# Two-layer graph neural network with edge gathers and message scatter-adds

A Trainium2 kernel in raw Bass, and a series of changes to it. Each change is traced through the code, then its result is given.

The kernel normalises the node features, runs two small perceptrons over 25 blocks of nodes, and then passes messages over `G` groups of 512 edges in two layers. The sync engine loads edge data, GpSimd gathers node rows and scatter-adds merged messages into DRAM tables, the tensor engine transposes and multiplies into eight PSUM banks, and the scalar and vector engines evaluate activations and elementwise steps. Each engine runs its own stream; `for_all` peels the first two steps and the last one and loops over the rest with buffers chosen by the parity `b`. Counted semaphores order all of it: each producer adds a fixed amount per step, and each consumer waits for a count computed from the step number. `by_kind` waits for `flag_ready`, reads `flag_i`, and picks a fast path with a 64-row window or a general path.

## The inputs

The reference program's inputs, by name, type and shape:

~~~text
x: float32 [12500, 32]
src: int32 [200000]
dst: int32 [200000]
edge_attr_32: float32 [200000, 32]
edge_attr_4: float32 [200000, 4]
edge_attr_8: float32 [200000, 8]
L0_gnn_W1a: float32 [32, 128]
L0_gnn_b1a: float32 [128]
L0_gnn_W2a: float32 [128, 32]
L0_gnn_b2a: float32 [32]
L0_gnn_W1b: float32 [32, 128]
L0_gnn_b1b: float32 [128]
L0_gnn_W2b: float32 [128, 32]
L0_gnn_b2b: float32 [32]
L1_gnn_fc_w1: float32 [8, 256]
L1_gnn_fc_w2: float32 [256, 256]
~~~

## The kernel

This version passes the check below. Parts that the changes do not touch are left out, as marked.

~~~python
from contextlib import ExitStack
import numpy as np
import concourse.bass as bass
from concourse import mybir
F32 = mybir.dt.float32
BF16 = mybir.dt.bfloat16
I32 = mybir.dt.int32
ALU = mybir.AluOpType
ACT = mybir.ActivationFunctionType
AX = mybir.AxisListType.X
P = 128
T = 4
GROUP = P * T
WINDOW = 64
TABLES = T
SLOTS = 6
SHIFT = 1000.0
def gnn_kernel(nc, x, src, dst, edge32, edge4, edge8, w1a, b1a, w2a, b2a, w1b, b1b, w2b, b2b,
               fc1, fc2, out):
    N, D = x.shape
    E = src.shape[0]
    H = w1a.shape[1]
    NB = edge8.shape[1]
    HID = fc1.shape[1]
    WN = fc2.shape[1]
    U = 8
    VEC = 3
    D2 = 2 * D
    G = -(-E // GROUP)
    SEEN = (G * GROUP - E) // T
    assert G % 2 == 1 and (G * GROUP - E) % T == 0 and SEEN <= P
    NP = 125
    NC = N // NP
    NBLK, BLK = 25, 4
    MBLK, MB = 20, 5
    assert NP * NC == N and NBLK * BLK == NC and MBLK * MB == NC and BLK * D == P and D == 4 * U
    ROWS = N + P
    NPAD = N + WINDOW
    EPS = 1e-5
    EPS_DENOM = 1e-7
    KS = SLOTS * NB
    A_SCALAR = float(np.sqrt(1.0 / 128.0))
    A_VECTOR = float(np.sqrt(3.0 / 128.0))
    INV3 = float(1.0 / np.sqrt(3.0))
    COMMON = float(np.sqrt(2.0) / np.sqrt(HID) / np.sqrt(E / N))
    BLOCK_SCALE = [A_SCALAR * COMMON, A_SCALAR * INV3 * COMMON, A_VECTOR * INV3 * COMMON, A_VECTOR * INV3 * COMMON]
    W_LOADS = 2 * 4 + 2
    ROWQ = [min(P, G - q * P) for q in range(-(-G // P))]
    acc_tab = [nc.dram_tensor(f"acc_tab{j}", (ROWS, D2), F32).ap() for j in range(TABLES)]
    acc1_tab = nc.dram_tensor("acc1_tab", (ROWS, D), F32).ap()
    h2_tab = nc.dram_tensor("h2_tab", (NPAD, D), F32).ap()
    h1_tab = nc.dram_tensor("h1_tab", (N, D), F32).ap()
    est_tab = nc.dram_tensor("est_tab", (G, KS, GROUP), BF16).ap()
    def nodes(a):
        return a[0:N, :].rearrange("(p c) d -> p c d", c=NC)
    def edges(a, g):
        start = E - GROUP if isinstance(g, int) and g == G - 1 else g * GROUP
        if len(a.shape) == 1:
            return a[bass.ds(start, GROUP)].rearrange("(p j) -> p j", j=T)
        return a[bass.ds(start, GROUP), :].rearrange("(p j) d -> p j d", j=T)
    ctx = ExitStack()
    with ctx:
        def sb(name, shape, dt=F32):
            return ctx.enter_context(nc.sbuf_tensor(name, shape, dt))
        def sem(name):
            return ctx.enter_context(nc.semaphore(name))
        ident = sb("ident", [P, P])
        identb = sb("identb", [P, P], BF16)
        later = sb("later", [P, P])
        iota_w = sb("iota_w", [P, WINDOW])
        trash = sb("trash", [P, 1])
        ones = sb("ones", [P, 1])
        w1s = [sb(f"w1s{k}", [D, H]) for k in range(2)]
        b1s = [sb(f"b1s{k}", [P, 1]) for k in range(2)]
        w2s = [sb(f"w2s{k}", [P, D]) for k in range(2)]
        b2s = [sb(f"b2s{k}", [P, D]) for k in range(2)]
        fc1f = sb("fc1f", [NB, HID])
        fc1r = sb("fc1r", [NB, 2, HID])
        fc1p = sb("fc1p", [NB, 3, HID], BF16)
        fc1s = sb("fc1s", [KS, HID], BF16)
        fc2s = sb("fc2s", [P, 2, WN])
        local = sb("local", [P, G, T])
        key_all = [sb(f"key_all{s}", [P, G, T]) for s in range(2)]
        rows_l = sb("rows_l", [P, GROUP])
        base_i = sb("base_i", [1, G], I32)
        bound = sb("bound", [P, 2 * len(ROWQ)])
        outside = sb("outside", [P, 2 * len(ROWQ)])
        outside_sum = sb("outside_sum", [P, 1])
        flag_i = sb("flag_i", [1, 1], I32)
        sum_t = sb("sum_t", [P, NPAD])
        x_sb = sb("x_sb", [P, NC, D])
        h_sb = sb("h_sb", [P, NC, D])
        h1_sb = sb("h1_sb", [P, NC, D])
        work = sb("work", [P, NC, D2])
        flat = work[:, :, :].rearrange("p c d -> p (c d)")
        tmp_a = flat[:, 0:NC * D].rearrange("p (c d) -> p c d", d=D)
        tmp_b = flat[:, NC * D:].rearrange("p (c d) -> p c d", d=D)
        small = [sb(f"small{k}", [P, NC]) for k in range(3)]
        stage = [sb(f"stage{b}", [P, P]) for b in range(2)]
        mst = [sb(f"mst{b}", [D2, MB, NP]) for b in range(2)]
        hid = [[sb(f"hid{b}{c}", [P, GROUP]) for c in range(2)] for b in range(2)]
        hid_n = [[hid[b][k][:, 0:BLK * NP].rearrange("p (c n) -> p c n", c=BLK) for k in range(2)] for b in range(2)]
        tab_in = [sb(f"tab_in{b}", [P, TABLES, MB, D2]) for b in range(2)]
        tab_flat_in = [tab_in[b][:, :, :, :].rearrange("p j c d -> p (j c d)") for b in range(2)]
        rows_i = tab_flat_in[0][:, 0:2 * GROUP].bitcast(I32).rearrange("p (s e) -> p s e", s=2)
        rows_f = tab_flat_in[1][:, 0:2 * GROUP].rearrange("p (s e) -> p s e", s=2)
        node_t = [tab_flat_in[b][0:D, 0:BLK * NP] for b in range(2)]
        gidx = [[sb(f"gidx{b}{s}", [P, T], I32) for s in range(2)] for b in range(2)]
        key = [[sb(f"key{b}{s}", [P, T]) for s in range(2)] for b in range(2)]
        keym = [[sb(f"keym{b}{s}", [P, T]) for s in range(2)] for b in range(2)]
        same = [[sb(f"same{b}{s}", [P, T, P]) for s in range(2)] for b in range(2)]
        count = [[sb(f"count{b}{s}", [P, T]) for s in range(2)] for b in range(2)]
        sidx_f = [[sb(f"sidx_f{b}{s}", [P, T]) for s in range(2)] for b in range(2)]
        sidx = [[sb(f"sidx{b}{s}", [P, T], I32) for s in range(2)] for b in range(2)]
        merged = [[sb(f"merged{b}{s}", [P, T, D2]) for s in range(2)] for b in range(2)]
        onehot = [sb(f"onehot{b}", [P, T, WINDOW]) for b in range(2)]
        got = [[sb(f"got{b}{s}", [P, T, D]) for s in range(2)] for b in range(2)]
        ea32 = [sb(f"ea32{b}", [P, T, D]) for b in range(2)]
        ea8 = [sb(f"ea8{b}", [P, T, NB]) for b in range(2)]
        rest8 = [sb(f"rest8{b}", [P, T, NB]) for b in range(2)]
        parts8 = [sb(f"parts8{b}", [P, T, SLOTS, NB], BF16) for b in range(2)]
        onehot_t = [mst[b][0:WINDOW, :, :].rearrange("w c n -> w (c n)")[:, 0:T * P]
                    .rearrange("w (t e) -> w t e", t=T) for b in range(2)]
        win = [sb(f"win{b}", [WINDOW, D]) for b in range(2)]
        pay = [[sb(f"pay{b}{s}", [P, T, D2]) for s in range(2)] for b in range(2)]
        est = [sb(f"est{b}", [KS, GROUP], BF16) for b in range(2)]
        ea4 = [sb(f"ea4{b}", [P, T, 4]) for b in range(2)]
        zc = [sb(f"zc{b}", [P, T, 6 * U]) for b in range(2)]
        vv = [sb(f"vv{b}", [P, T, U, VEC]) for b in range(2)]
        prod = [sb(f"prod{h}", [P, 2, 6, U, U]) for h in range(2)]
        red = [sb(f"red{b}", [P, T, 6, U]) for b in range(2)]
        outer = [sb(f"outer{b}", [P, T, U, VEC]) for b in range(2)]
        mess = [sb(f"mess{b}", [P, T, D]) for b in range(2)]
        bank = [ctx.enter_context(nc.psum_tensor(f"bank{i}", [P, 512], F32)) for i in range(8)]
        in_loads = sem("in_loads")
        w_loads = sem("w_loads")
        c_pool = sem("c_pool")
        zeroed = sem("zeroed")
        tab_zero = sem("tab_zero")
        fc_parts = sem("fc_parts")
        fc_scaled = sem("fc_scaled")
        rows_ready = sem("rows_ready")
        rows_turned = sem("rows_turned")
        rows_kept = sem("rows_kept")
        base_turned = sem("base_turned")
        base_kept = sem("base_kept")
        outside_ready = sem("outside_ready")
        outside_counted = sem("outside_counted")
        chained = sem("chained")
        passed = {e.engine: sem(f"passed_{k}") for k, e in enumerate([nc.sync, nc.gpsimd, nc.tensor])}
        row_loads = sem("row_loads")
        fc_moved = sem("fc_moved")
        flag_ready = sem("flag_ready")
        variance_ready = sem("variance_ready")
        root_ready = sem("root_ready")
        h_ready = sem("h_ready")
        staged = sem("staged")
        turned = sem("turned")
        turned_kept = sem("turned_kept")
        hid_mm = sem("hid_mm")
        hid_kept = sem("hid_kept")
        out_mm = sem("out_mm")
# ... lines 163 to 221 left out
        l1_outer = sem("l1_outer")
        l1_mess = sem("l1_mess")
        l1_oh = sem("l1_oh")
        l1_win = sem("l1_win")
        l1_added = sem("l1_added")
        l1_key = sem("l1_key")
        l1_spread = sem("l1_spread")
        l1_same = sem("l1_same")
        l1_sidxf = sem("l1_sidxf")
        l1_sidx = sem("l1_sidx")
        l1_merge = sem("l1_merge")
        l1_merged = sem("l1_merged")
        edges1_pool = sem("edges1_pool")
        edges1_dve = sem("edges1_dve")
        def wait(eng, s, n):
            if not isinstance(n, int) or n > 0:
                eng.wait_ge(s, n)
        def stand(eng):
            eng.sem_inc(passed[eng.engine], 1)
        def for_all(eng, n, step):
            step(0, 0, 0)
            step(1, 0, 1)
            with eng.Fori(1, n // 2) as i:
                step(i * 2, i, 0)
                step(i * 2 + 1, i, 1)
            step(n - 1, (n - 1) // 2, 0)
        def by_kind(eng, fast, general):
            eng.wait_ge(flag_ready, 1)
            n_outside = eng.value_load(flag_i[0:1, 0:1], min_val=0, max_val=4 * P * len(ROWQ))
            with eng.If(n_outside > 0):
                general()
            with eng.Else():
                fast()
        block = ctx.enter_context(nc.Block())
        @block.sync
        def _(sp):
            sp.dma_start(x_sb[0:NP, :, :], nodes(x)).then_inc(in_loads, 16)
            for k, (w1, b1, w2, b2) in enumerate([(w1a, b1a, w2a, b2a), (w1b, b1b, w2b, b2b)]):
                sp.dma_start(w1s[k][:, :], w1).then_inc(w_loads, 16)
                sp.dma_start(b1s[k][:, :], b1.rearrange("(h a) -> h a", a=1)).then_inc(w_loads, 16)
                sp.dma_start(w2s[k][:, :], w2).then_inc(w_loads, 16)
                sp.dma_start(b2s[k][:, :], b2.rearrange("(a d) -> a d", a=1).to_broadcast([P, D])).then_inc(w_loads, 16)
            sp.dma_start(fc1f[:, :], fc1).then_inc(w_loads, 16)
            sp.dma_start(fc2s[:, :, :], fc2.rearrange("(c k) n -> k c n", c=2)).then_inc(w_loads, 16)
            sp.wait_ge(fc_parts, 1)
            for k, part in enumerate([0, 1, 2, 0, 1, 0]):
                sp.dma_start(fc1s[k * NB:(k + 1) * NB, :], fc1p[:, part, :]).then_inc(fc_moved, 16)
            sp.wait_ge(out_kept, 2 * NBLK)
            sp.dma_start(nodes(h2_tab), tmp_b[0:NP, :, :]).then_inc(h2_stored, 16)
            sp.wait_ge(zeroed, 1)
            sp.dma_start(h2_tab[N:NPAD, :], sum_t[0:WINDOW, 0:D]).then_inc(h2_stored, 16)
            sp.wait_ge(h2_stored, 32)
            def layer0(general):
                ns = 2 if general else 1
                def step(g, n, b):
                    wait(sp, sig_done, g - 1)
                    stand(sp)
                    sp.dma_start(ea32[b][:, :, :], edges(edge32, g)).then_inc(ea32_in[b], 16)
                    wait(sp, gathered[b], n * (16 * T * ns))
                    stand(sp)
                    sp.dma_start(gidx[b][0][:, :], edges(src, g)).then_inc(gidx_in[b], 16)
                    if general:
                        sp.dma_start(gidx[b][1][:, :], edges(dst, g)).then_inc(gidx_in[b], 16)
                    wait(sp, parts_ready, g - 1)
                    stand(sp)
                    sp.dma_start(ea8[b][:, :, :], edges(edge8, g)).then_inc(ea8_in[b], 16)
                    if not general:
                        wait(sp, dst_rows, g - 1)
                        stand(sp)
                        base = sp.value_load(base_i[0:1, bass.ds(g, 1)], min_val=0, max_val=N - 1)
                        sp.dma_start(win[b][:, :], h2_tab[bass.ds(base, WINDOW), :]).then_inc(win_in[b], 16)
                    if not (isinstance(g, int) and g == 0):
                        store(g - 1, 1 - b)
                def store(g, b):
                    wait(sp, est_ready, g + 1)
                    stand(sp)
                    sp.dma_start(est_tab[bass.ds(g, 1), :, :].rearrange("a k e -> (a k) e"), est[b][:, :])\
                      .then_inc(est_out[b], 16)
                for_all(sp, G, step)
                store(G - 1, (G - 1) % 2)
                sp.wait_ge(est_out[0], 16 * (G // 2 + 1))
                sp.wait_ge(est_out[1], 16 * (G // 2))
            by_kind(sp, lambda: layer0(False), lambda: layer0(True))
            sp.wait_ge(edges0_pool, 1)
            def tables(m, b):
                for j in range(TABLES):
                    sp.dma_start(tab_in[b][0:NP, j, :, :], nodes(acc_tab[j])[:, bass.ds(m * MB, MB), :])\
                      .then_inc(m_tabs[b], 16)
# ... lines 310 to 315 left out
                    tables(i * 2 + b, b)
            sp.wait_ge(h_ready, 2)
            sp.dma_start(nodes(h1_tab), h_sb[0:NP, :, :]).then_inc(h1_stored, 16)
            sp.wait_ge(h1_stored, 16)
            def layer1(g, n, b):
                wait(sp, l1_mess, g - 1)
                stand(sp)
                sp.dma_start(ea4[b][:, :, :], edges(edge4, g)).then_inc(l1_ea4_in[b], 16)
                wait(sp, l1_mlp1, (g - 1) * 2)
                stand(sp)
                sp.dma_start(est[b][:, :], est_tab[bass.ds(g, 1), :, :].rearrange("a k e -> (a k) e"))\
                  .then_inc(l1_est_in[b], 16)
                wait(sp, l1_gathered[b], n * (16 * T))
                stand(sp)
                sp.dma_start(gidx[b][0][:, :], edges(src, g)).then_inc(l1_gidx_in[b], 16)
            for_all(sp, G, layer1)
            sp.wait_ge(edges1_pool, 1)
            sp.dma_start(h1_sb[0:NP, :, :], nodes(acc1_tab)).then_inc(tab1_read, 16)
            sp.wait_ge(m1_added, MBLK + 1)
            sp.dma_start(nodes(out), x_sb[0:NP, :, :]).then_inc(stored, 16)
            sp.wait_ge(stored, 16)
        @block.gpsimd
        def _(pool):
            nc.gpsimd.memset(sum_t[:, :], 0.0).then_inc(zeroed, 1)
            nc.gpsimd.memset(ones[:, :], 1.0).then_inc(c_pool, 1)
            nc.gpsimd.memset(ident[:, :], 0.0).then_inc(c_pool, 1)
            nc.gpsimd.memset(later[:, :], 1.0).then_inc(c_pool, 1)
            pool.wait_ge(c_pool, 3)
            nc.gpsimd.affine_select(out=ident[:, :], in_=ident[:, :], compare_op=ALU.not_equal, fill=1.0, base=0,
                                    pattern=[[-1, P]], channel_multiplier=1).then_inc(c_pool, 1)
            nc.gpsimd.affine_select(out=later[:, :], in_=later[:, :], compare_op=ALU.is_ge, fill=0.0, base=0,
                                    pattern=[[1, P]], channel_multiplier=-1).then_inc(c_pool, 1)
            nc.gpsimd.iota(iota_w[:, :], pattern=[[1, WINDOW]], base=0, channel_multiplier=0,
                           allow_small_or_imprecise_dtypes=True).then_inc(c_pool, 1)
            nc.gpsimd.iota(trash[:, :], pattern=[[0, 1]], base=N, channel_multiplier=1,
                           allow_small_or_imprecise_dtypes=True).then_inc(c_pool, 1)
            pool.wait_ge(c_pool, 7)
            nc.gpsimd.tensor_copy(identb[:, :], ident[:, :]).then_inc(c_pool, 1)
            for q, rows in enumerate(ROWQ):
                wait(pool, rows_ready, q)
                for s, a in enumerate([src, dst]):
# ... lines 357 to 369 left out
            def layer0(general):
                ns = 2 if general else 1
                def gather(g, n, b):
                    pool.wait_ge(gidx_in[b], n * (16 * ns) + 16 * ns)
                    wait(pool, pay1_ready, g - 1)
                    if general:
                        wait(pool, pay0_ready, g - 1)
                    stand(pool)
                    for s in range(ns):
                        for j in range(T):
                            pool.indirect_dma_start(got[b][s][:, j, :], None, h2_tab,
                                                    bass.IndirectOffsetOnAxis(ap=gidx[b][s][:, j:j + 1], axis=0))\
                                .then_inc(gathered[b], 16)
                def step(g, n, b):
                    if not (isinstance(g, int) and g == G - 1):
                        gather(g + 1, n + b, 1 - b)
                    pool.wait_ge(merged_ready, g + 1)
                    pool.wait_ge(sidx_ready, (g + 1) * ns)
                    for s in range(ns):
                        for j in range(T):
                            wait(pool, scattered[j], (g * ns + s) * 16)
                            stand(pool)
                            pool.indirect_dma_start(acc_tab[j],
                                                    bass.IndirectOffsetOnAxis(ap=sidx[b][s][:, j:j + 1], axis=0),
                                                    merged[b][s][:, j, :], None, compute_op=ALU.add)\
                                .then_inc(scattered[j], 16)
                gather(0, 0, 0)
                for_all(pool, G, step)
                for j in range(TABLES):
                    pool.wait_ge(scattered[j], 16 * G * ns)
            by_kind(pool, lambda: layer0(False), lambda: layer0(True))
            nc.gpsimd.memset(count[0][0][0:1, 0:1], 0.0).then_inc(edges0_pool, 1)
            pool.wait_ge(m_staged, MBLK)
            nc.gpsimd.memset(sum_t[0:D, :], 0.0).then_inc(sum_zeroed, 1)
            pool.wait_ge(h1_stored, 16)
            def layer1(general):
                def gather(g, n, b):
                    pool.wait_ge(l1_gidx_in[b], n * 16 + 16)
                    wait(pool, l1_z, (g - 1) * 3)
                    wait(pool, l1_s1, g - 1)
                    stand(pool)
                    for j in range(T):
                        pool.indirect_dma_start(got[b][0][:, j, :], None, h1_tab,
                                                bass.IndirectOffsetOnAxis(ap=gidx[b][0][:, j:j + 1], axis=0))\
                            .then_inc(l1_gathered[b], 16)
                def step(g, n, b):
                    if not (isinstance(g, int) and g == G - 1):
                        gather(g + 1, n + b, 1 - b)
                    pool.wait_ge(l1_merged, g + 1)
                    pool.wait_ge(l1_sidx, g + 1)
                    for j in range(T):
                        wait(pool, l1_scattered, (g * T + j) * 16)
                        stand(pool)
                        pool.indirect_dma_start(acc1_tab,
                                                bass.IndirectOffsetOnAxis(ap=sidx[b][1][:, j:j + 1], axis=0),
                                                merged[b][1][:, j, 0:D], None, compute_op=ALU.add)\
                            .then_inc(l1_scattered, 16)
# ... lines 427 to 430 left out
                else:
                    for_all(pool, G, gather)
            by_kind(pool, lambda: layer1(False), lambda: layer1(True))
            nc.gpsimd.memset(count[0][0][0:1, 0:1], 0.0).then_inc(edges1_pool, 1)
        @block.scalar
        def _(act):
            def root(k):
                act.wait_ge(variance_ready, k + 1)
                nc.scalar.activation(small[2][0:NP, :], small[1][0:NP, :], ACT.Sqrt).then_inc(root_ready, 1)
            root(0)
            act.wait_ge(w_loads, 16 * W_LOADS)
            act.wait_ge(h_ready, 1)
            def perceptron(m, n, b):
                wait(act, turned, m - 1)
                nc.scalar.copy(stage[b][0:NP, 0:P],
                               h_sb[0:NP, bass.ds(m * BLK, BLK), :].rearrange("p c d -> p (c d)")).then_inc(staged, 1)
                wait(act, out_mm, (m - 1) * 2)
                for k in range(2):
                    act.wait_ge(hid_mm, m * 2 + (k + 1))
                    nc.scalar.activation(hid_n[b][k][:, :, :],
                                         bank[1 + k][:, 0:BLK * NP].rearrange("p (c n) -> p c n", c=BLK), ACT.Relu,
                                         bias=b1s[k][:, 0:1]).then_inc(hid_kept, 1)
            for_all(act, NBLK, perceptron)
            def layer0(general):
                ns = 2 if general else 1
                def step(g, n, b):
                    act.wait_ge(ea32_in[b], n * 16 + 16)
                    wait(act, merge_done, g - 1)
                    if not general:
                        wait(act, win_summed, g - 1)
                    for s in range(2):
                        gate = nc.scalar.activation(pay[b][s][:, :, 0:D], ea32[b][:, :, :], ACT.Sigmoid)
                    gate.then_inc(sig_done, 1)
                    act.wait_ge(ea8_in[b], n * 16 + 16)
                    wait(act, parts_turned, g - 1)
                    nc.scalar.copy(parts8[b][:, :, 0:3, :],
                                   ea8[b][:, :, :].rearrange("p t (a k) -> p t a k", a=1).to_broadcast([P, T, 3, NB]))\
                      .then_inc(part1_done, 1)
                    act.wait_ge(rest_done, g + 1)
                    nc.scalar.copy(parts8[b][:, :, 3:5, :],
                                   rest8[b][:, :, :].rearrange("p t (a k) -> p t a k", a=1).to_broadcast([P, T, 2, NB]))\
                      .then_inc(part2_done, 1)
                    if not general:
                        act.wait_ge(oh_turned, g + 1)
                        wait(act, dst_rows, g - 1)
                        nc.scalar.copy(onehot_t[b][:, :, :].rearrange("w t e -> w (t e)"), bank[1][0:WINDOW, :])\
                          .then_inc(oht_ready, 1)
                    act.wait_ge(parts_turned, g + 1)
                    wait(act, est_out[b], n * 16)
                    nc.scalar.copy(est[b][:, :], bank[5][0:KS, 0:GROUP // 2].bitcast(BF16)).then_inc(est_ready, 1)
                    act.wait_ge(merge_done, g + 1)
                    for j in range(T):
                        wait(act, scattered[j], (g - 1) * (16 * ns))
                    for s in range(ns):
                        kept = nc.scalar.copy(merged[b][s][:, :, :].rearrange("p t d -> p (t d)"),
                                              bank[3 + s][:, 0:T * D2])
                    kept.then_inc(merged_ready, 1)
                for_all(act, G, step)
# ... lines 489 to 504 left out
            def layer1(general):
                def step(g, n, b):
                    for c in range(2):
                        act.wait_ge(l1_mlp1, g * 2 + (c + 1))
                        wait(act, l1_mlp2, (g - 1) * 2)
                        nc.scalar.activation(hid[b][c][:, :], bank[c][:, :], ACT.Relu).then_inc(l1_relu, 1)
                    act.wait_ge(l1_gathered[b], n * (16 * T) + 16 * T)
                    wait(act, l1_prod, (g - 1) * 2)
                    nc.scalar.copy(zc[b][:, :, 2 * U:3 * U], got[b][0][:, :, 0:U]).then_inc(l1_s1, 1)
                    if general:
                        act.wait_ge(l1_merge, g + 1)
                        wait(act, l1_scattered, (g - 1) * (16 * T))
                        nc.scalar.copy(merged[b][1][:, :, 0:D],
                                       bank[6][:, 0:T * D].rearrange("p (t d) -> p t d", t=T)).then_inc(l1_merged, 1)
# ... lines 519 to 521 left out
            merge_all(D, m1_staged, m1_turned)
        @block.tensor
        def _(pe):
            pe.wait_ge(c_pool, 8)
            for q, rows in enumerate(ROWQ):
                pe.wait_ge(rows_ready, q + 1)
                wait(pe, rows_kept, 3 * q)
                for s, table in enumerate([rows_f[0:rows, 0, :], rows_f[0:rows, 1, :], rows_l[0:rows, :]]):
                    for j in range(T):
                        mm = nc.tensor.transpose(bank[s][:, j * P:j * P + rows], table[:, j:GROUP:T],
                                                 ident[0:rows, 0:rows])
                mm.then_inc(rows_turned, 1)
                nc.tensor.transpose(bank[3][0:1, q * P:q * P + rows], rows_f[0:rows, 1, 0:1],
                                    ident[0:rows, 0:rows]).then_inc(base_turned, 1)
            pe.wait_ge(outside_ready, 1)
            nc.tensor.matmul(bank[4][0:1, 0:1], ones[:, :], outside_sum[:, :], start=True, stop=True)\
              .then_inc(outside_counted, 1)
            pe.wait_ge(w_loads, 16 * W_LOADS)
            pe.wait_ge(flag_ready, 1)
            def perceptron(m, n, b):
                pe.wait_ge(staged, m + 1)
                wait(pe, turned_kept, m)
                stand(pe)
                for c in range(BLK):
                    mm = nc.tensor.transpose(bank[0][0:D, c * NP:(c + 1) * NP], stage[b][0:NP, c * D:(c + 1) * D],
                                             ident[0:NP, 0:NP])
                mm.then_inc(turned, 1)
                pe.wait_ge(turned_kept, m + 1)
                for k in range(2):
                    wait(pe, hid_kept, m * 2 - (1 - k))
                    nc.tensor.matmul(bank[1 + k][:, 0:BLK * NP], w1s[k][:, :], node_t[b][:, :],
                                     start=True, stop=True).then_inc(hid_mm, 1)
                for k in range(2):
                    pe.wait_ge(hid_kept, m * 2 + (k + 1))
                    wait(pe, out_kept, m * 2 - (1 - k))
                    for c in range(BLK):
                        mm = nc.tensor.matmul(bank[3 + k][0:NP, c * D:(c + 1) * D], hid_n[b][k][:, c, :], w2s[k][:, :],
                                              start=True, stop=True)
                    mm.then_inc(out_mm, 1)
            for_all(pe, NBLK, perceptron)
            def spread(keys, to, s_done):
                for j in range(T):
                    mm = nc.tensor.matmul(to[:, j * P:(j + 1) * P], keys[:, j:j + 1].to_broadcast([P, P]), ident[:, :],
                                          start=True, stop=True)
                mm.then_inc(s_done, 1)
            def layer0(general):
                ns = 2 if general else 1
                def step(g, n, b):
# ... lines 570 to 573 left out
                    if not general:
# ... lines 575 to 577 left out
                        for j in range(T):
                            mm = nc.tensor.transpose(bank[1][0:WINDOW, j * P:(j + 1) * P], onehot[b][:, j, :],
                                                     ident[:, :])
                        mm.then_inc(oh_turned, 1)
                    pe.wait_ge(parts_ready, g + 1)
                    wait(pe, est_ready, g)
                    stand(pe)
                    turned_parts = bank[5][0:KS, 0:GROUP // 2].bitcast(BF16)
                    for j in range(T):
                        mm = nc.tensor.transpose(turned_parts[:, j * P:(j + 1) * P],
                                                 parts8[b][:, j, :, :].rearrange("p s k -> p (s k)"), identb[:, :])
                    mm.then_inc(parts_turned, 1)
                    if not general:
                        pe.wait_ge(oht_ready, g + 1)
                        pe.wait_ge(win_in[b], n * 16 + 16)
                        wait(pe, pay0_ready, g)
                        for j in range(T):
                            mm = nc.tensor.matmul(bank[2][:, j * D:(j + 1) * D], onehot_t[b][:, j, :], win[b][:, :],
                                                  start=True, stop=True)
                        mm.then_inc(dst_rows, 1)
                    pe.wait_ge(pay0_ready, g + 1)
                    if general:
# ... lines 600 to 602 left out
                    for s in range(ns):
                        for j in range(T):
                            mm = nc.tensor.matmul(bank[3 + s][:, j * D2:(j + 1) * D2], same[b][s][:, j, :],
                                                  pay[b][s][:, j, :], start=True, stop=True)
                    mm.then_inc(merge_done, 1)
                    if not general:
                        pe.wait_ge(pay1_ready, g + 1)
                        wait(pe, sum_added, g)
                        for j in range(T):
                            mm = nc.tensor.matmul(bank[4][0:D2, 0:WINDOW], pay[b][1][:, j, :], onehot[b][:, j, :],
                                                  start=(j == 0), stop=(j == T - 1))
                        mm.then_inc(win_summed, 1)
                for_all(pe, G, step)
            by_kind(pe, lambda: layer0(False), lambda: layer0(True))
            def merge_all(width, s_staged, s_turned, s_added):
                def merging(m, b):
                    pe.wait_ge(s_staged, m + 1)
                    wait(pe, s_added, m - 1)
                    stand(pe)
                    for c in range(MB):
                        mm = nc.tensor.transpose(bank[6 + b][0:NP, c * width:(c + 1) * width], mst[b][0:width, c, :],
                                                 ident[0:width, 0:width])
                    mm.then_inc(s_turned, 1)
                merging(0, 0)
                merging(1, 1)
# ... lines 628 to 631 left out
            def layer1(general):
                def mlp1(g, n, b):
                    pe.wait_ge(l1_est_in[b], n * 16 + 16)
                    for c in range(2):
                        wait(pe, l1_relu, (g - 1) * 2 + (c + 1))
                        nc.tensor.matmul(bank[c][:, :], fc1s[:, c * P:(c + 1) * P], est[b][:, :],
                                         start=True, stop=True).then_inc(l1_mlp1, 1)
                def window(g, b):
                    pe.wait_ge(l1_mess, g + 1)
                    pe.wait_ge(l1_oh, g + 1)
                    wait(pe, l1_added, g)
                    for j in range(T):
                        mm = nc.tensor.matmul(bank[6][0:D, 0:WINDOW], mess[b][:, j, :], onehot[b][:, j, :],
                                              start=(j == 0), stop=(j == T - 1))
                    mm.then_inc(l1_win, 1)
                def step(g, n, b):
                    if not (isinstance(g, int) and g == G - 1):
                        mlp1(g + 1, n + b, 1 - b)
                    pe.wait_ge(l1_relu, g * 2 + 2)
                    for h in range(2):
                        wait(pe, l1_prod, g * 2 + (h - 3))
                        for t in range(2):
                            for c in range(2):
                                j = 2 * h + t
                                mm = nc.tensor.matmul(bank[2 + 2 * b + h][:, t * WN:(t + 1) * WN],
                                                      hid[b][c][:, j * P:(j + 1) * P], fc2s[:, c, :],
                                                      start=(c == 0), stop=(c == 1))
                        mm.then_inc(l1_mlp2, 1)
                    if general:
                        pe.wait_ge(l1_key, g + 1)
                        wait(pe, l1_same, g * T)
                        spread(key[b][1], bank[7], l1_spread)
                        pe.wait_ge(l1_same, g * T + T)
                        pe.wait_ge(l1_mess, g + 1)
                        wait(pe, l1_merged, g)
                        for j in range(T):
                            mm = nc.tensor.matmul(bank[6][:, j * D:(j + 1) * D], same[b][1][:, j, :], mess[b][:, j, :],
                                                  start=True, stop=True)
                        mm.then_inc(l1_merge, 1)
                    elif not (isinstance(g, int) and g == 0):
                        window(g - 1, 1 - b)
# ... lines 673 to 681 left out
        def _(dve):
            made = [0]
            def chain(ins):
                made[0] += 1
                ins.then_inc(chained, 1)
                dve.wait_ge(chained, made[0])
            dve.wait_ge(w_loads, 16 * W_LOADS)
            chain(nc.vector.tensor_scalar(fc1f[:, :], fc1f[:, :], float(1.0 / np.sqrt(NB)), None, ALU.mult))
            chain(nc.vector.tensor_copy(fc1p[:, 0, :], fc1f[:, :]))
# ... lines 691 to 731 left out
            dve.wait_ge(rows_kept, 3 * len(ROWQ) + 3)
            nc.vector.tensor_copy(flag_i[:, :], bank[4][0:1, 0:1]).then_inc(flag_ready, 1)
            def norm_relu(v, to, k):
                def wide(a):
                    return a[0:NP, :].rearrange("p (c a) -> p c a", a=1).to_broadcast([NP, NC, D])
# ... lines 737 to 741 left out
                nc.vector.tensor_scalar(small[1][0:NP, :], small[0][0:NP, :], 1.0 / D, EPS, ALU.mult, ALU.add)\
                  .then_inc(variance_ready, 1)
                dve.wait_ge(root_ready, k + 1)
                chain(nc.vector.reciprocal(small[0][0:NP, :], small[2][0:NP, :]))
                return nc.vector.scalar_tensor_tensor(out=to, in0=tmp_a[0:NP], scalar=0.0, in1=wide(small[0]),
                                                      op0=ALU.max, op1=ALU.mult)
            dve.wait_ge(in_loads, 16)
            norm_relu(x_sb[0:NP, :, :], h_sb[0:NP, :, :], 0).then_inc(h_ready, 1)
            dve.wait_ge(h_ready, 1)
            def perceptron(m, n, b):
                dve.wait_ge(turned, m + 1)
                wait(dve, hid_mm, (m - 1) * 2)
                nc.vector.tensor_copy(node_t[b][:, :], bank[0][0:D, 0:BLK * NP]).then_inc(turned_kept, 1)
                for k, to in enumerate([h1_sb, tmp_b]):
                    dve.wait_ge(out_mm, m * 2 + (k + 1))
                    nc.vector.tensor_tensor(to[0:NP, bass.ds(m * BLK, BLK), :],
                                            bank[3 + k][0:NP, 0:P].rearrange("p (c d) -> p c d", d=D),
                                            b2s[k][0:NP, :].rearrange("p (a d) -> p a d", a=1)
                                            .to_broadcast([NP, BLK, D]), ALU.add).then_inc(out_kept, 1)
            for_all(dve, NBLK, perceptron)
            def in_window(b, g, s_done):
                nc.vector.tensor_tensor(onehot[b][:, :, :],
                                        iota_w[:, :].rearrange("p (a w) -> p a w", a=1).to_broadcast([P, T, WINDOW]),
                                        local[:, bass.ds(g, 1), :].rearrange("p a (t o) -> p (a t) o", o=1)
                                        .to_broadcast([P, T, WINDOW]), ALU.is_equal).then_inc(s_done, 1)
# ... lines 767 to 790 left out
            def layer0(general):
                ns = 2 if general else 1
                def step(g, n, b):
                    wait(dve, key_spread, (g - 1) * ns)
                    for s in range(ns):
                        take_keys(b, g, s, key_ready)
                    if not general:
                        if not (isinstance(g, int) and g == 0):
                            dve.wait_ge(win_summed, g)
                            add_window(g - 1, D2, bank[4], sum_added)
                        in_window(b, g, oh_ready)
                    dve.wait_ge(part1_done, g + 1)
                    nc.vector.tensor_tensor(rest8[b][:, :, :], ea8[b][:, :, :], parts8[b][:, :, 0, :], ALU.subtract)\
                      .then_inc(rest_done, 1)
                    dve.wait_ge(part2_done, g + 1)
                    nc.vector.tensor_tensor(parts8[b][:, :, 5, :], rest8[b][:, :, :], parts8[b][:, :, 3, :],
                                            ALU.subtract).then_inc(parts_ready, 1)
                    wait(dve, merge_done, g - 1)
                    for s in range(ns):
                        dve.wait_ge(key_spread, g * ns + (s + 1))
                        compare(b, s, bank[s], same_ready)
                    for j in range(T):
                        wait(dve, scattered[j], (g - 1) * (16 * ns))
                    for s in range(ns):
                        scatter_rows(b, s, g * (T * ns) + T * (s + 1), same_ready, g * ns + (s + 1), sidxf_done,
                                     sidx_ready)
                    dve.wait_ge(sig_done, g + 1)
                    if general:
                        dve.wait_ge(gathered[b], n * (16 * T * ns) + 16 * T * ns)
                        nc.vector.tensor_tensor(pay[b][0][:, :, D:D2], pay[b][0][:, :, 0:D], got[b][1][:, :, :],
                                                ALU.mult).then_inc(pay0_ready, 1)
                    else:
                        dve.wait_ge(dst_rows, g + 1)
                        nc.vector.tensor_tensor(pay[b][0][:, :, D:D2], pay[b][0][:, :, 0:D],
                                                bank[2][:, 0:T * D].rearrange("p (t d) -> p t d", t=T),
                                                ALU.mult).then_inc(pay0_ready, 1)
                        dve.wait_ge(gathered[b], n * (16 * T) + 16 * T)
                    nc.vector.tensor_tensor(pay[b][1][:, :, D:D2], pay[b][1][:, :, 0:D], got[b][0][:, :, :],
                                            ALU.mult).then_inc(pay1_ready, 1)
                for_all(dve, G, step)
                if not general:
                    dve.wait_ge(win_summed, G)
                    add_window(G - 1, D2, bank[4], sum_added)
                    dve.wait_ge(sum_added, G)
# ... lines 835 to 863 left out
            def layer1(general):
                def factors(g, n, b):
                    rows = got[b][0]
                    dve.wait_ge(l1_gathered[b], n * (16 * T) + 16 * T)
                    dve.wait_ge(l1_ea4_in[b], n * 16 + 16)
                    s2 = ea4[b][:, :, 0:1]
                    v2 = ea4[b][:, :, 1:4]
# ... lines 871 to 881 left out
                def step(g, n, b):
# ... lines 883 to 926 left out
                    nc.vector.tensor_tensor(mess[b][:, :, U:D].rearrange("p t (w i) -> p t w i", i=VEC),
                                            outer[b][:, :, :, :],
                                            r[:, :, 3:6, :].rearrange("p t i w -> p t w i"),
                                            ALU.add).then_inc(l1_mess, 1)
                    if general:
                        dve.wait_ge(l1_spread, g + 1)
# ... lines 933 to 957 left out
_INS = ['x', 'src', 'dst', 'edge_attr_32', 'edge_attr_4', 'edge_attr_8', 'L0_gnn_W1a', 'L0_gnn_b1a', 'L0_gnn_W2a',
        'L0_gnn_b2a', 'L0_gnn_W1b', 'L0_gnn_b1b', 'L0_gnn_W2b', 'L0_gnn_b2b', 'L1_gnn_fc_w1', 'L1_gnn_fc_w2']
def kernel(**inputs):
# ... lines 961 to 966 left out
    for name in _INS:
        a = _np.ascontiguousarray(inputs[name])
        arrays[f"in_{name}_dram"] = a
        args.append(nc.dram_tensor(f"in_{name}_dram", a.shape, _mybir.dt.from_np(a.dtype), kind="ExternalInput").ap())
    out = nc.dram_tensor("out_0_dram", inputs["x"].shape, _mybir.dt.float32, kind="ExternalOutput").ap()
# ... lines 972 to 975 left out
~~~

## The check

Each version is built for the chip and then run in the instruction-level simulator with its race detector on. The run must end, and the outputs must be finite and agree with the reference within bounds. A version can fail by a data race (a PSUM bank conflict among them), a semaphore race, a deadlock, NaN or inf, wrong values, a read of memory that it has not written, or a refusal by the build. The simulator fills memory that was never written with NaN and refuses most reads of bytes that still belong to an earlier tile.

## Change 1, to the kernel above

~~~diff
--- before.py
+++ after.py
@@ -147,7 +147,6 @@
         outside_ready = sem("outside_ready")
         outside_counted = sem("outside_counted")
         chained = sem("chained")
-        passed = {e.engine: sem(f"passed_{k}") for k, e in enumerate([nc.sync, nc.gpsimd, nc.tensor])}
         row_loads = sem("row_loads")
         fc_moved = sem("fc_moved")
         flag_ready = sem("flag_ready")
@@ -237,7 +236,7 @@
             if not isinstance(n, int) or n > 0:
                 eng.wait_ge(s, n)
         def stand(eng):
-            eng.sem_inc(passed[eng.engine], 1)
+            eng.wait_ge(flag_ready, 1)
         def for_all(eng, n, step):
             step(0, 0, 0)
             step(1, 0, 1)
~~~

The change drops the `passed` semaphores and makes `stand` a wait for `flag_ready` to reach 1 in place of a semaphore increment. Two things are to be checked: whether `flag_ready` reaches 1 without depending on any instruction behind a `stand`, and whether each wait in front of a `stand` holds back the DMA or matmul that follows it when no increment stands between them.

`flag_ready` is raised by the vector engine's copy of `bank[4][0:1, 0:1]` into `flag_i`. The matmul that fills this element, the `ROWQ` transposes and the sync engine's weight loads are all printed ahead of any `stand` on their engines. On the tensor engine `pe.wait_ge(flag_ready, 1)` comes before `perceptron`. On the sync engine and GpSimd the printed calls lie inside or after `by_kind`, which begins with `eng.wait_ge(flag_ready, 1)`. The new wait therefore repeats one that its engine has already passed, and it cannot close a circle.

In `layer0` the sync engine's stream reads `wait(sp, gathered[b], n * (16 * T * ns))`, then `stand(sp)`, then the DMA into `gidx[b][0]`. A DMA's semaphore waits are served on the issuing sequencer before dispatch, so two waits in a row both precede the load. GpSimd's `wait(pool, scattered[j], ...)` holds back its scatter in the same way. On the tensor engine `wait(pe, turned_kept, m)` precedes the transposes in its stream, so `bank[0]` is refilled only after the copy has read it. No printed line waits for `passed`, so its increments ordered nothing between engines; the waits in front of them did, and they all remain.

Verdict: it passes the check.

Result: the version passed the check.

## Change 2, on top of change 1

~~~diff
--- before.py
+++ after.py
@@ -44,7 +44,7 @@
     INV3 = float(1.0 / np.sqrt(3.0))
     COMMON = float(np.sqrt(2.0) / np.sqrt(HID) / np.sqrt(E / N))
     BLOCK_SCALE = [A_SCALAR * COMMON, A_SCALAR * INV3 * COMMON, A_VECTOR * INV3 * COMMON, A_VECTOR * INV3 * COMMON]
-    W_LOADS = 2 * 4 + 2
+    W_LOADS = 2 * (P // D + 3) + 2
     ROWQ = [min(P, G - q * P) for q in range(-(-G // P))]
     acc_tab = [nc.dram_tensor(f"acc_tab{j}", (ROWS, D2), F32).ap() for j in range(TABLES)]
     acc1_tab = nc.dram_tensor("acc1_tab", (ROWS, D), F32).ap()
@@ -70,7 +70,7 @@
         iota_w = sb("iota_w", [P, WINDOW])
         trash = sb("trash", [P, 1])
         ones = sb("ones", [P, 1])
-        w1s = [sb(f"w1s{k}", [D, H]) for k in range(2)]
+        w1s = [sb(f"w1s{k}", [P, H]) for k in range(2)]
         b1s = [sb(f"b1s{k}", [P, 1]) for k in range(2)]
         w2s = [sb(f"w2s{k}", [P, D]) for k in range(2)]
         b2s = [sb(f"b2s{k}", [P, D]) for k in range(2)]
@@ -97,6 +97,7 @@
         tmp_b = flat[:, NC * D:].rearrange("p (c d) -> p c d", d=D)
         small = [sb(f"small{k}", [P, NC]) for k in range(3)]
         stage = [sb(f"stage{b}", [P, P]) for b in range(2)]
+        node_t = [sb(f"node_t{b}", [P, NP]) for b in range(2)]
         mst = [sb(f"mst{b}", [D2, MB, NP]) for b in range(2)]
         hid = [[sb(f"hid{b}{c}", [P, GROUP]) for c in range(2)] for b in range(2)]
         hid_n = [[hid[b][k][:, 0:BLK * NP].rearrange("p (c n) -> p c n", c=BLK) for k in range(2)] for b in range(2)]
@@ -104,7 +105,6 @@
         tab_flat_in = [tab_in[b][:, :, :, :].rearrange("p j c d -> p (j c d)") for b in range(2)]
         rows_i = tab_flat_in[0][:, 0:2 * GROUP].bitcast(I32).rearrange("p (s e) -> p s e", s=2)
         rows_f = tab_flat_in[1][:, 0:2 * GROUP].rearrange("p (s e) -> p s e", s=2)
-        node_t = [tab_flat_in[b][0:D, 0:BLK * NP] for b in range(2)]
         gidx = [[sb(f"gidx{b}{s}", [P, T], I32) for s in range(2)] for b in range(2)]
         key = [[sb(f"key{b}{s}", [P, T]) for s in range(2)] for b in range(2)]
         keym = [[sb(f"keym{b}{s}", [P, T]) for s in range(2)] for b in range(2)]
@@ -256,7 +256,8 @@
         def _(sp):
             sp.dma_start(x_sb[0:NP, :, :], nodes(x)).then_inc(in_loads, 16)
             for k, (w1, b1, w2, b2) in enumerate([(w1a, b1a, w2a, b2a), (w1b, b1b, w2b, b2b)]):
-                sp.dma_start(w1s[k][:, :], w1).then_inc(w_loads, 16)
+                for r in range(P // D):
+                    sp.dma_start(w1s[k][r * D:(r + 1) * D, :], w1).then_inc(w_loads, 16)
                 sp.dma_start(b1s[k][:, :], b1.rearrange("(h a) -> h a", a=1)).then_inc(w_loads, 16)
                 sp.dma_start(w2s[k][:, :], w2).then_inc(w_loads, 16)
                 sp.dma_start(b2s[k][:, :], b2.rearrange("(a d) -> a d", a=1).to_broadcast([P, D])).then_inc(w_loads, 16)
@@ -548,8 +549,10 @@
                 pe.wait_ge(turned_kept, m + 1)
                 for k in range(2):
                     wait(pe, hid_kept, m * 2 - (1 - k))
-                    nc.tensor.matmul(bank[1 + k][:, 0:BLK * NP], w1s[k][:, :], node_t[b][:, :],
-                                     start=True, stop=True).then_inc(hid_mm, 1)
+                    for c in range(BLK):
+                        mm = nc.tensor.matmul(bank[1 + k][:, c * P:c * P + NP], w1s[k][c * D:(c + 1) * D, :],
+                                              node_t[b][c * D:(c + 1) * D, :], start=True, stop=True)
+                    mm.then_inc(hid_mm, 1)
                 for k in range(2):
                     pe.wait_ge(hid_kept, m * 2 + (k + 1))
                     wait(pe, out_kept, m * 2 - (1 - k))
@@ -750,7 +753,7 @@
             def perceptron(m, n, b):
                 dve.wait_ge(turned, m + 1)
                 wait(dve, hid_mm, (m - 1) * 2)
-                nc.vector.tensor_copy(node_t[b][:, :], bank[0][0:D, 0:BLK * NP]).then_inc(turned_kept, 1)
+                nc.vector.tensor_copy(node_t[b][:, :], bank[0][:, 0:NP]).then_inc(turned_kept, 1)
                 for k, to in enumerate([h1_sb, tmp_b]):
                     dve.wait_ge(out_mm, m * 2 + (k + 1))
                     nc.vector.tensor_tensor(to[0:NP, bass.ds(m * BLK, BLK), :],
~~~

The change loads `w1s` once per 32-partition slice, gives `node_t` buffers of its own, and splits each first-layer perceptron matmul into four, one per slice. Two things are to be checked: whether the transposes into `bank[0]` write every partition and column that the copy into `node_t` reads, and whether the ScalarE activation reads from `bank[1 + k]` the columns that the four matmuls write.

The transposes still write `bank[0][0:D, c * NP:(c + 1) * NP]`, which is partitions 0 to 31 and columns 0 to 499. The copy now reads `bank[0][:, 0:NP]`, which is 128 partitions and columns 0 to 124. In partitions 32 to 127 it takes nothing that this step wrote.

The four matmuls write 125 columns each from 0, 128, 256 and 384. The activation still reads `0:BLK * NP` as runs from 0, 125, 250 and 375. Both mismatches spoil values, which are compared only at the end.

What is met first lies in the loop over `c`. The stationary slices `w1s[k][c * D:(c + 1) * D, :]` start at partitions 0, 32, 64 and 96, so they occupy four row tiles of the array, which work concurrently. All four write 128 partitions of one `bank[1 + k]`, and no wait stands between them. The Trainium skill's page "PSUM — Partial Sum Buffer" says that different row tiles may not access one bank together and that software must order them; disjoint columns do not help. In step 0, with `k` = 0, the matmul of `c` = 1 writes `bank[1]` unordered against that of `c` = 0.

Verdict: it fails with a data race.

Result: the version failed with a data race.

~~~text
PsumBankConflict: PSUM bank conflict (core 0): PE WRITE(bank1) and the earlier PE WRITE(bank1) both use PSUM bank 1, partitions 0-31, and nothing orders them: the earlier instruction is PE instruction #58 and engine PE is only synchronized with PE instructions through #57. PSUM collision: two Tensor Engine matmuls from different row tiles (stationary operands at SBUF partitions 0 and 32, tiling mode 32x128) write the same PSUM bank quadrant (partitions 0-127 and 0-127) without ordering. The PE array runs different row tiles of one tiling mode concurrently; on trn2 this is NRT error 1004 (PSUM_COLLISION) at 4 or more fp32 columns per matmul and silently wrong sums at 1-2 columns. Order the two with a semaphore wait, or put them on different banks. (neuron-cc's scheduler fences such pairs, in a pass concourse does not run; Tile serializes the accesses to each PSUM bank.)
[cut]
~~~

## Change 3, to the kernel above

~~~diff
--- before.py
+++ after.py
@@ -44,7 +44,7 @@
     INV3 = float(1.0 / np.sqrt(3.0))
     COMMON = float(np.sqrt(2.0) / np.sqrt(HID) / np.sqrt(E / N))
     BLOCK_SCALE = [A_SCALAR * COMMON, A_SCALAR * INV3 * COMMON, A_VECTOR * INV3 * COMMON, A_VECTOR * INV3 * COMMON]
-    W_LOADS = 2 * 4 + 2
+    W_LOADS = 2 * (P // D + 3) + 2
     ROWQ = [min(P, G - q * P) for q in range(-(-G // P))]
     acc_tab = [nc.dram_tensor(f"acc_tab{j}", (ROWS, D2), F32).ap() for j in range(TABLES)]
     acc1_tab = nc.dram_tensor("acc1_tab", (ROWS, D), F32).ap()
@@ -70,7 +70,7 @@
         iota_w = sb("iota_w", [P, WINDOW])
         trash = sb("trash", [P, 1])
         ones = sb("ones", [P, 1])
-        w1s = [sb(f"w1s{k}", [D, H]) for k in range(2)]
+        w1s = [sb(f"w1s{k}", [P, H]) for k in range(2)]
         b1s = [sb(f"b1s{k}", [P, 1]) for k in range(2)]
         w2s = [sb(f"w2s{k}", [P, D]) for k in range(2)]
         b2s = [sb(f"b2s{k}", [P, D]) for k in range(2)]
@@ -97,6 +97,7 @@
         tmp_b = flat[:, NC * D:].rearrange("p (c d) -> p c d", d=D)
         small = [sb(f"small{k}", [P, NC]) for k in range(3)]
         stage = [sb(f"stage{b}", [P, P]) for b in range(2)]
+        node_t = [sb(f"node_t{b}", [P, NP]) for b in range(2)]
         mst = [sb(f"mst{b}", [D2, MB, NP]) for b in range(2)]
         hid = [[sb(f"hid{b}{c}", [P, GROUP]) for c in range(2)] for b in range(2)]
         hid_n = [[hid[b][k][:, 0:BLK * NP].rearrange("p (c n) -> p c n", c=BLK) for k in range(2)] for b in range(2)]
@@ -104,7 +105,6 @@
         tab_flat_in = [tab_in[b][:, :, :, :].rearrange("p j c d -> p (j c d)") for b in range(2)]
         rows_i = tab_flat_in[0][:, 0:2 * GROUP].bitcast(I32).rearrange("p (s e) -> p s e", s=2)
         rows_f = tab_flat_in[1][:, 0:2 * GROUP].rearrange("p (s e) -> p s e", s=2)
-        node_t = [tab_flat_in[b][0:D, 0:BLK * NP] for b in range(2)]
         gidx = [[sb(f"gidx{b}{s}", [P, T], I32) for s in range(2)] for b in range(2)]
         key = [[sb(f"key{b}{s}", [P, T]) for s in range(2)] for b in range(2)]
         keym = [[sb(f"keym{b}{s}", [P, T]) for s in range(2)] for b in range(2)]
@@ -257,7 +257,8 @@
         def _(sp):
             sp.dma_start(x_sb[0:NP, :, :], nodes(x)).then_inc(in_loads, 16)
             for k, (w1, b1, w2, b2) in enumerate([(w1a, b1a, w2a, b2a), (w1b, b1b, w2b, b2b)]):
-                sp.dma_start(w1s[k][:, :], w1).then_inc(w_loads, 16)
+                for r in range(P // D):
+                    sp.dma_start(w1s[k][r * D:(r + 1) * D, :], w1).then_inc(w_loads, 16)
                 sp.dma_start(b1s[k][:, :], b1.rearrange("(h a) -> h a", a=1)).then_inc(w_loads, 16)
                 sp.dma_start(w2s[k][:, :], w2).then_inc(w_loads, 16)
                 sp.dma_start(b2s[k][:, :], b2.rearrange("(a d) -> a d", a=1).to_broadcast([P, D])).then_inc(w_loads, 16)
@@ -448,7 +449,7 @@
                 for k in range(2):
                     act.wait_ge(hid_mm, m * 2 + (k + 1))
                     nc.scalar.activation(hid_n[b][k][:, :, :],
-                                         bank[1 + k][:, 0:BLK * NP].rearrange("p (c n) -> p c n", c=BLK), ACT.Relu,
+                                         bank[1 + k][:, :].rearrange("p (c n) -> p c n", c=BLK)[:, :, 0:NP], ACT.Relu,
                                          bias=b1s[k][:, 0:1]).then_inc(hid_kept, 1)
             for_all(act, NBLK, perceptron)
             def layer0(general):
@@ -542,15 +543,14 @@
                 pe.wait_ge(staged, m + 1)
                 wait(pe, turned_kept, m)
                 stand(pe)
-                for c in range(BLK):
-                    mm = nc.tensor.transpose(bank[0][0:D, c * NP:(c + 1) * NP], stage[b][0:NP, c * D:(c + 1) * D],
-                                             ident[0:NP, 0:NP])
-                mm.then_inc(turned, 1)
+                nc.tensor.transpose(bank[0][:, 0:NP], stage[b][0:NP, 0:P], ident[0:NP, 0:NP]).then_inc(turned, 1)
                 pe.wait_ge(turned_kept, m + 1)
                 for k in range(2):
                     wait(pe, hid_kept, m * 2 - (1 - k))
-                    nc.tensor.matmul(bank[1 + k][:, 0:BLK * NP], w1s[k][:, :], node_t[b][:, :],
-                                     start=True, stop=True).then_inc(hid_mm, 1)
+                    for c in range(BLK):
+                        mm = nc.tensor.matmul(bank[1 + k][:, c * P:c * P + NP], w1s[k][c * D:(c + 1) * D, :],
+                                              node_t[b][c * D:(c + 1) * D, :], start=True, stop=True)
+                    mm.then_inc(hid_mm, 1)
                 for k in range(2):
                     pe.wait_ge(hid_kept, m * 2 + (k + 1))
                     wait(pe, out_kept, m * 2 - (1 - k))
@@ -751,7 +751,7 @@
             def perceptron(m, n, b):
                 dve.wait_ge(turned, m + 1)
                 wait(dve, hid_mm, (m - 1) * 2)
-                nc.vector.tensor_copy(node_t[b][:, :], bank[0][0:D, 0:BLK * NP]).then_inc(turned_kept, 1)
+                nc.vector.tensor_copy(node_t[b][:, :], bank[0][:, 0:NP]).then_inc(turned_kept, 1)
                 for k, to in enumerate([h1_sb, tmp_b]):
                     dve.wait_ge(out_mm, m * 2 + (k + 1))
                     nc.vector.tensor_tensor(to[0:NP, bass.ds(m * BLK, BLK), :],
~~~

The change transposes four node blocks at once into separate `node_t` buffers and runs the first perceptron layer as four matmuls over 32-partition slices of a replicated `w1s`. Two things are to be checked: whether `w_loads` at `16 * W_LOADS` covers every weight load, and whether the four matmuls fill, with matching slices, exactly the columns of `bank[1 + k]` that the activation reads.

`W_LOADS` is 2 * (4 + 3) + 2 = 16. The sync engine issues, for each `k`, four slices of `w1s` plus `b1s`, `w2s` and `b2s`, and then `fc1f` and `fc2s`: 16 loads of 16, or 256. The waits for 256 cover every load.

The single transpose puts block `c` on partitions 32c to 32c + 31 of `bank[0]`, and the copy keeps this layout in `node_t[b]`. Each slice meets its copy of the weights. The matmuls write columns 128c to 128c + 124, and the activation reads the first `NP` of each run of 128, so the columns agree.

The writes themselves do not hold. The stationary slices start at partitions 0, 32, 64 and 96 with 32 rows each, so the four matmuls use different row strips of the array and execute concurrently. Each writes all 128 partitions of the same `bank[1 + k]`. Such writes into one bank and quadrant collide whatever their columns, and the only increment, on `hid_mm`, follows the last of them. In step 0, with `k` = 0, the matmul of `c` = 1 enters `bank[1]` with nothing ordering it behind that of `c` = 0.

Verdict: it fails with a data race.

Result: the version failed with a data race.

~~~text
PsumBankConflict: PSUM bank conflict (core 0): PE WRITE(bank1) and the earlier PE WRITE(bank1) both use PSUM bank 1, partitions 0-31, and nothing orders them: the earlier instruction is PE instruction #55 and engine PE is only synchronized with PE instructions through #54. PSUM collision: two Tensor Engine matmuls from different row tiles (stationary operands at SBUF partitions 0 and 32, tiling mode 32x128) write the same PSUM bank quadrant (partitions 0-127 and 0-127) without ordering. The PE array runs different row tiles of one tiling mode concurrently; on trn2 this is NRT error 1004 (PSUM_COLLISION) at 4 or more fp32 columns per matmul and silently wrong sums at 1-2 columns. Order the two with a semaphore wait, or put them on different banks. (neuron-cc's scheduler fences such pairs, in a pass concourse does not run; Tile serializes the accesses to each PSUM bank.)
[cut]
~~~

## Change 4, to the kernel above

~~~diff
--- before.py
+++ after.py
@@ -131,7 +131,9 @@
         red = [sb(f"red{b}", [P, T, 6, U]) for b in range(2)]
         outer = [sb(f"outer{b}", [P, T, U, VEC]) for b in range(2)]
         mess = [sb(f"mess{b}", [P, T, D]) for b in range(2)]
-        bank = [ctx.enter_context(nc.psum_tensor(f"bank{i}", [P, 512], F32)) for i in range(8)]
+        BANK = 512
+        pair = [ctx.enter_context(nc.psum_tensor(f"pair{i}", [P, 2 * BANK], F32)) for i in range(4)]
+        bank = [pair[i // 2][:, (i % 2) * BANK:(i % 2 + 1) * BANK] for i in range(8)]
         in_loads = sem("in_loads")
         w_loads = sem("w_loads")
         c_pool = sem("c_pool")
~~~

The change allocates PSUM as four tensors `pair` of 1024 fp32 columns and makes each `bank[i]` a 512-column slice of one of them. Two things are to be checked: whether each `bank[i]` is exactly one PSUM bank, so that engines working on two halves of a pair stay independent, and whether further slices and the `bitcast(BF16)` of `bank[5]` address the intended bytes.

Each `pair` row is 2 * 512 fp32, or 4 KiB, which is two PSUM banks of 2 KiB. Four pairs take 16 KiB, the whole of a partition's PSUM, so they lie on 4 KiB boundaries without gaps. `bank[i]` takes columns 0 to 511 or 512 to 1023, exactly one bank. The Trainium skill's page "PSUM — Partial Sum Buffer" says that a starting matmul clears written bits only in the bank that holds its output. Transposes into `bank[5]` therefore leave the four-step sum in `bank[4]` alone, although both lie in `pair[2]`. Engines on two halves touch different banks, and the semaphores for each are unchanged.

A further slice such as `bank[1][0:WINDOW, :]` adds to the offset of its half and keeps a row of 1024 fp32. `bank[5][0:KS, 0:GROUP // 2]` covers 256 fp32 from byte 2048 of `pair[2]`. As BF16 this is 512 elements from element 1024, the same 1024 bytes. The tensor engine's transposes fill them as four runs of 128, and the scalar engine's copy reads them through the same expression, so writer and reader agree.

Verdict: it passes the check.

Result: the version passed the check.

## Change 5, on top of change 1

~~~diff
--- before.py
+++ after.py
@@ -70,7 +70,7 @@
         iota_w = sb("iota_w", [P, WINDOW])
         trash = sb("trash", [P, 1])
         ones = sb("ones", [P, 1])
-        w1s = [sb(f"w1s{k}", [D, H]) for k in range(2)]
+        w1s = [sb(f"w1s{k}", [P, H]) for k in range(2)]
         b1s = [sb(f"b1s{k}", [P, 1]) for k in range(2)]
         w2s = [sb(f"w2s{k}", [P, D]) for k in range(2)]
         b2s = [sb(f"b2s{k}", [P, D]) for k in range(2)]
@@ -97,6 +97,7 @@
         tmp_b = flat[:, NC * D:].rearrange("p (c d) -> p c d", d=D)
         small = [sb(f"small{k}", [P, NC]) for k in range(3)]
         stage = [sb(f"stage{b}", [P, P]) for b in range(2)]
+        node_t = [sb(f"node_t{b}", [P, NP]) for b in range(2)]
         mst = [sb(f"mst{b}", [D2, MB, NP]) for b in range(2)]
         hid = [[sb(f"hid{b}{c}", [P, GROUP]) for c in range(2)] for b in range(2)]
         hid_n = [[hid[b][k][:, 0:BLK * NP].rearrange("p (c n) -> p c n", c=BLK) for k in range(2)] for b in range(2)]
@@ -104,7 +105,6 @@
         tab_flat_in = [tab_in[b][:, :, :, :].rearrange("p j c d -> p (j c d)") for b in range(2)]
         rows_i = tab_flat_in[0][:, 0:2 * GROUP].bitcast(I32).rearrange("p (s e) -> p s e", s=2)
         rows_f = tab_flat_in[1][:, 0:2 * GROUP].rearrange("p (s e) -> p s e", s=2)
-        node_t = [tab_flat_in[b][0:D, 0:BLK * NP] for b in range(2)]
         gidx = [[sb(f"gidx{b}{s}", [P, T], I32) for s in range(2)] for b in range(2)]
         key = [[sb(f"key{b}{s}", [P, T]) for s in range(2)] for b in range(2)]
         keym = [[sb(f"keym{b}{s}", [P, T]) for s in range(2)] for b in range(2)]
@@ -256,7 +256,8 @@
         def _(sp):
             sp.dma_start(x_sb[0:NP, :, :], nodes(x)).then_inc(in_loads, 16)
             for k, (w1, b1, w2, b2) in enumerate([(w1a, b1a, w2a, b2a), (w1b, b1b, w2b, b2b)]):
-                sp.dma_start(w1s[k][:, :], w1).then_inc(w_loads, 16)
+                for r in range(P // D):
+                    sp.dma_start(w1s[k][r * D:(r + 1) * D, :], w1).then_inc(w_loads, 16)
                 sp.dma_start(b1s[k][:, :], b1.rearrange("(h a) -> h a", a=1)).then_inc(w_loads, 16)
                 sp.dma_start(w2s[k][:, :], w2).then_inc(w_loads, 16)
                 sp.dma_start(b2s[k][:, :], b2.rearrange("(a d) -> a d", a=1).to_broadcast([P, D])).then_inc(w_loads, 16)
@@ -447,7 +448,7 @@
                 for k in range(2):
                     act.wait_ge(hid_mm, m * 2 + (k + 1))
                     nc.scalar.activation(hid_n[b][k][:, :, :],
-                                         bank[1 + k][:, 0:BLK * NP].rearrange("p (c n) -> p c n", c=BLK), ACT.Relu,
+                                         bank[1 + k][:, :].rearrange("p (c n) -> p c n", c=BLK)[:, :, 0:NP], ACT.Relu,
                                          bias=b1s[k][:, 0:1]).then_inc(hid_kept, 1)
             for_all(act, NBLK, perceptron)
             def layer0(general):
@@ -541,15 +542,14 @@
                 pe.wait_ge(staged, m + 1)
                 wait(pe, turned_kept, m)
                 stand(pe)
-                for c in range(BLK):
-                    mm = nc.tensor.transpose(bank[0][0:D, c * NP:(c + 1) * NP], stage[b][0:NP, c * D:(c + 1) * D],
-                                             ident[0:NP, 0:NP])
-                mm.then_inc(turned, 1)
+                nc.tensor.transpose(bank[0][:, 0:NP], stage[b][0:NP, 0:P], ident[0:NP, 0:NP]).then_inc(turned, 1)
                 pe.wait_ge(turned_kept, m + 1)
                 for k in range(2):
                     wait(pe, hid_kept, m * 2 - (1 - k))
-                    nc.tensor.matmul(bank[1 + k][:, 0:BLK * NP], w1s[k][:, :], node_t[b][:, :],
-                                     start=True, stop=True).then_inc(hid_mm, 1)
+                    for c in range(BLK):
+                        mm = nc.tensor.matmul(bank[1 + k][:, c * P:c * P + NP], w1s[k][c * D:(c + 1) * D, :],
+                                              node_t[b][c * D:(c + 1) * D, :], start=True, stop=True)
+                    mm.then_inc(hid_mm, 1)
                 for k in range(2):
                     pe.wait_ge(hid_kept, m * 2 + (k + 1))
                     wait(pe, out_kept, m * 2 - (1 - k))
@@ -750,7 +750,7 @@
             def perceptron(m, n, b):
                 dve.wait_ge(turned, m + 1)
                 wait(dve, hid_mm, (m - 1) * 2)
-                nc.vector.tensor_copy(node_t[b][:, :], bank[0][0:D, 0:BLK * NP]).then_inc(turned_kept, 1)
+                nc.vector.tensor_copy(node_t[b][:, :], bank[0][:, 0:NP]).then_inc(turned_kept, 1)
                 for k, to in enumerate([h1_sb, tmp_b]):
                     dve.wait_ge(out_mm, m * 2 + (k + 1))
                     nc.vector.tensor_tensor(to[0:NP, bass.ds(m * BLK, BLK), :],
~~~

The change transposes four node blocks at once into separate `node_t` buffers, loads `w1s` once per 32-partition slice, and splits each first-layer matmul into four. Two things are to be checked: whether the activation reads from `bank[1 + k]` exactly the columns that the four matmuls write, and whether `w_loads` at `16 * W_LOADS` means that all weight loads have landed.

The four matmuls write columns 128c to 128c + 124 of `bank[1 + k]`. The activation views the bank as four runs of 128 and reads `0:NP` of each. The columns agree.

`W_LOADS` is still 2 * 4 + 2 = 10, so the waits ask for 160. The sync engine now issues four slices of `w1s` plus three loads for each `k`, and then `fc1f` and `fc2s`: 16 loads, or 256 counts. The loads run on DMA engines that finish independently, so 160 can be made up of the first ten loads or of a set that includes the last ones. Taken in issue order, ten loads end with the third `w1s[1]` slice, while `fc1f` is the fifteenth. Right after its wait the vector engine scales `fc1f`, which may not have landed.

A second fault is that the four matmuls, on different row strips of the array, write one bank with no wait between them. It comes later: they need `turned_kept`, which the vector engine raises only after its wait for `w_loads`. The wait for 160 is therefore where it breaks: it does not identify the loads that met it.

Verdict: it fails with a semaphore race.

Result: the version failed with a semaphore race.

~~~text
SemaphoreRace: DVE (I-3170) waits for semaphore $101 w_loads >= 160, which can be met by SP (I-53) (incremented it to 16), SP (I-54) (incremented it to 32), SP (I-55) (incremented it to 48), SP (I-56) (incremented it to 64), SP (I-57) (incremented it to 80), SP (I-58) (incremented it to 96), SP (I-59) (incremented it to 112), SP (I-60) (incremented it to 128), SP (I-61) (incremented it to 144), SP (I-62) (incremented it to 160) and also by SP (I-59) (incremented it to 112), SP (I-60) (incremented it to 128), SP (I-61) (incremented it to 144), SP (I-62) (incremented it to 160), SP (I-63) (incremented it to 176), SP (I-64) (incremented it to 192), SP (I-65) (incremented it to 208), SP (I-66) (incremented it to 224), SP (I-67) (incremented it to 240), SP (I-68) (incremented it to 256): on hardware the wait may pass after either.
~~~

## Change 6, to the kernel above

~~~diff
--- before.py
+++ after.py
@@ -542,10 +542,7 @@
                 pe.wait_ge(staged, m + 1)
                 wait(pe, turned_kept, m)
                 stand(pe)
-                for c in range(BLK):
-                    mm = nc.tensor.transpose(bank[0][0:D, c * NP:(c + 1) * NP], stage[b][0:NP, c * D:(c + 1) * D],
-                                             ident[0:NP, 0:NP])
-                mm.then_inc(turned, 1)
+                nc.tensor.transpose(bank[0][:, 0:NP], stage[b][0:NP, 0:P], ident[0:NP, 0:NP]).then_inc(turned, 1)
                 pe.wait_ge(turned_kept, m + 1)
                 for k in range(2):
                     wait(pe, hid_kept, m * 2 - (1 - k))
~~~

The change replaces the `BLK` transposes of `stage[b]` in the tensor engine's `perceptron` by one transpose of all its 128 columns into `bank[0][:, 0:NP]`. Two things are to be checked: whether `turned` rises once per block as its waiters count, and whether `bank[0][0:D, 0:BLK * NP]`, which the copy into `node_t[b]` reads, holds the four transposed blocks of that step.

`turned` was raised by the last of four transposes and is now raised by the only one, so it still gains 1 per step over 25 steps. The vector engine's `dve.wait_ge(turned, m + 1)` and the scalar engine's `wait(act, turned, m - 1)` count as they should. The order of the engines holds.

The transpose of `stage[b][0:NP, 0:P]` has 128 output partitions and 125 columns. Block 0 lands on partitions 0 to 31, and blocks 1, 2 and 3 land on partitions 32 to 127, all in columns 0 to 124. The copy still reads `bank[0][0:D, 0:BLK * NP]`, which is partitions 0 to 31 and columns 0 to 499. Its first 125 columns are block 0. Its columns 125 to 499 were not written in this step; the row transposes into `bank[s]` with `s` = 0 had used that area, for index data.

The first-layer matmul takes all 500 columns of `node_t[b]`, so three node blocks in four get hidden values from foreign numbers. They pass into `h1_sb` and `tmp_b`, then through `h2_tab` into the gathered messages and on to the output.

Verdict: it gives wrong values.

Result: the version gave wrong values.

~~~text
output 0 (12500, 32): relative error 2.671e-01 (under 2e-2 is asked for); farthest at (5818, 1): 3.061807870864868 for 0.32089126110076904
~~~
